# A change to a kernel

A Trainium2 kernel in raw Bass. Each change is traced through the code before it is run; then its result is given, and at the end why.

## The inputs

From the reference program:

~~~python
kernel_name = 'mk_gnn_preln_d4_gnn_r64_9f0d3f'
~~~

The reference program's inputs, by name, type and shape:

~~~text
x: float32 [50000, 128]
src: int32 [25000]
dst: int32 [25000]
edge_attr_16: float32 [25000, 16]
L0_gnn_Ws: float32 [5, 128, 128]
L0_gnn_Wes: float32 [5, 16, 128]
L0_gnn_a_srcs: float32 [5, 128]
L0_gnn_a_dsts: float32 [5, 128]
L0_gnn_a_edges: float32 [5, 128]
L0_gnn_biases: float32 [5, 128]
L0_gnn_mid_ws: float32 [3, 128, 128]
L1_gnn_W: float32 [128, 128]
L1_gnn_b_lin: float32 [128]
L1_gnn_alpha: float32 [1, 4, 64]
L1_gnn_bias: float32 [128]
L2_gnn_nbr_w: float32 [128, 128]
L2_gnn_self_w: float32 [128, 128]
L2_gnn_b: float32 [128]
L3_gnn_Ws0: float32 [128, 256]
L3_gnn_Wn0: float32 [128, 256]
L3_gnn_b0: float32 [256]
L3_gnn_Ws1: float32 [256, 256]
L3_gnn_Wn1: float32 [256, 256]
L3_gnn_b1: float32 [256]
L3_gnn_Ws2: float32 [256, 128]
L3_gnn_Wn2: float32 [256, 128]
L3_gnn_b2: float32 [128]
~~~

## The kernel

This version passes the check below. Parts that the changes do not touch are left out, as marked.

~~~python
import math
from contextlib import ExitStack
import concourse.bass as bass
from concourse import mybir
F32 = mybir.dt.float32
I32 = mybir.dt.int32
U8 = mybir.dt.uint8
ACT = mybir.ActivationFunctionType
ALU = mybir.AluOpType
AX = mybir.AxisListType.X
P = 128
D = 128
MAC = 512
K4 = MAC // P
# ... lines 15 to 50 left out
def spread_row(row, m):
    return chunk(row.rearrange("(a e) -> a e", a=1), m, MAC).broadcast_to([P, MAC])
def chunk(t, m, w):
    return t[:, m * w:(m + 1) * w] if isinstance(m, int) else t[:, bass.ds(m * w, w)]
class Dims:
    def __init__(self, n, e):
# ... lines 57 to 61 left out
        self.ET, self.EP, self.QP = 4 * self.EM, MAC * self.EM, 2 * self.EM
# ... lines 63 to 70 left out
def prepare_edges(nc, c, src, dst, ea):
    d, S = c.d, Signals(nc, "edges")
    QP, ET, E, NP = d.QP, d.ET, d.E, d.NP
    qf, rem = E // 256, E % 256
    n1 = (E - 1) // 256
    with ExitStack() as st:
        def sb(name, shape, dt=F32):
            return st.enter_context(nc.sbuf_tensor(f"{S.tag}_{name}", shape, dt))
# ... lines 79 to 87 left out
        ps = st.enter_context(nc.psum_tensor("pe_ps", [P, 8, 128], F32))
# ... lines 89 to 123 left out
        def _(v):
# ... lines 125 to 132 left out
            v.tensor_copy(dR[:], di[:]).then_inc(S("rows"), 1)
            v.wait_ge(S("rows"), 1)
# ... lines 135 to 166 left out
            for j in range(2):
                v.tensor_copy(c.dstF[:, j::2], ps[:, j, 0:QP])
                v.tensor_copy(c.srcF[:, j::2], ps[:, 2 + j, 0:QP])
                last = v.tensor_copy(c.canonI[:, j::2], ps[:, 4 + j, 0:QP])
            last.then_inc(S("cols"), 1)
            v.wait_ge(S("cols"), 1)
# ... lines 173 to 175 left out
            v.tensor_copy(c.wholeF[:], ps[0:4, 6, 0:QP]).then_inc(S("wF"), 1)
            v.tensor_copy(c.wholeB[:], ps[0:4, 7, 0:QP]).then_inc(S("m6"), 1)
# ... lines 178 to 180 left out
        def _(pe):
            pe.wait_ge(S("ident"), 1)
            pe.wait_ge(S("rows"), 1)
            pe.wait_ge(S("c0"), 1)
            pe.wait_ge(S("canon_rows"), 1)
            for n, r in enumerate((dR, sR, t3)):
                for j in range(2):
                    last = pe.transpose(ps[:, 2 * n + j, 0:QP], r[0:QP, j * P:(j + 1) * P], c.ident[0:QP, 0:QP])
            last.then_inc(S("columns"), 1)
            pe.wait_ge(S("whole"), 1)
            pe.wait_ge(S("cols"), 1)
            pe.transpose(ps[0:4, 6, 0:QP], wf[0:QP, :], c.ident[0:QP, 0:QP])
            pe.transpose(ps[0:4, 7, 0:QP], wb[0:QP, :], c.ident[0:QP, 0:QP]).then_inc(S("chains"), 1)
    S.end()
def prepare_weights(nc, c, w):
    d, S = c.d, Signals(nc, "weights")
    QP, EL_ROWS = d.QP, 256
    qf, rem = d.E // 256, d.E % 256
    with ExitStack() as st:
        def sb(name, shape, dt=F32):
            return st.enter_context(nc.sbuf_tensor(f"{S.tag}_{name}", shape, dt))
# ... lines 202 to 215 left out
        ps = st.enter_context(nc.psum_tensor("w_ps", [P, 512], F32))
# ... lines 217 to 260 left out
        def _(v):
# ... lines 262 to 312 left out
            v.tensor_scalar(c.bm[:], ps[:, 0:3], 1.0 - ALPHA, None, ALU.mult).then_inc(S("bm"), 1)
        @block.tensor
        def _(pe):
# ... lines 316 to 324 left out
            for i in range(3):
                last = pe.matmul(ps[:, i:i + 1], c.M[:, i, :], bcol[:, i:i + 1], start=True, stop=True)
# ... lines 327 to 332 left out
class Norm:
    def __init__(self, st, nc, S, name, par):
        def sb(n, shape):
            return [st.enter_context(nc.sbuf_tensor(f"{S.tag}_{name}_{n}{i}", shape, F32)) for i in range(par)]
        self.S, self.name = S, name
# ... lines 338 to 340 left out
        S, n = self.S, self.name
# ... lines 342 to 345 left out
        S, n = self.S, self.name
# ... lines 347 to 352 left out
        S, n = self.S, self.name
# ... lines 354 to 356 left out
        S, n = self.S, self.name
# ... lines 358 to 360 left out
        S, n = self.S, self.name
# ... lines 362 to 364 left out
        S, n = self.S, self.name
# ... lines 366 to 375 left out
        S, n = self.S, self.name
# ... lines 377 to 392 left out
FLY = 4
# ... lines 394 to 405 left out
def store_rows(sp, S, nm, n, table, g, b, buf, stores, name="st"):
    if isinstance(g, int) and g == nm - 1:
        before = (b - 1) % FLY
# ... lines 409 to 412 left out
    def __init__(self, st, nc, c, S, width=D):
        self.c, self.S = c, S
# ... lines 415 to 423 left out
        c, S, d = self.c, self.S, self.c.d
# ... lines 425 to 433 left out
        c, S, d = self.c, self.S, self.c.d
# ... lines 435 to 446 left out
        c, S, d = self.c, self.S, self.c.d
# ... lines 448 to 466 left out
def nodes_gat(nc, c, x):
    d, S = c.d, Signals(nc, "gatn")
    N, NM = d.N, d.NM
    with ExitStack() as st:
        def each(name, shape, dt=F32):
            return [st.enter_context(nc.sbuf_tensor(f"{S.tag}_{name}{i}", shape, dt)) for i in range(FLY)]
# ... lines 473 to 480 left out
        tmp = st.enter_context(nc.sbuf_tensor(f"{S.tag}_tmp", [P, d.ET], I32))
        jobs = PoolJobs(st, nc, c, S)
        ln0, ln1 = Norm(st, nc, S, "ln0", FLY), Norm(st, nc, S, "ln1", FLY)
        psR = [st.enter_context(nc.psum_tensor(f"{S.tag}_psR{i}", [P, MAC], F32)) for i in range(FLY)]
# ... lines 485 to 532 left out
        def _(v):
# ... lines 534 to 561 left out
            def body(gb, ahead, after):
# ... lines 563 to 578 left out
                for g, b in gb:
                    v.wait_ge(S("rows5"), g + 1)
                    v.tensor_tensor(hp[5][b][:, :, 0:D], k4(psR[b]), row(c.blin[:, 0:D]), ALU.add)
# ... lines 582 to 593 left out
        def _(act):
            act.sem_inc(S("rows_free"), FLY)
            act.sem_inc(S("hp0_free"), FLY)
            def copies(gb, out, src, ready, done):
                for g, b in gb:
                    act.wait_ge(S(ready), g + 1)
                    act.activation(out[b][:], src[b][:], ACT.Copy).then_inc(S(done), 1)
            def row_copy(g, b, l):
                act.wait_ge(S(f"rows{l}"), g + 1)
                act.activation(hp[l][b][:, :, 0:D], k4(psR[b]), ACT.Copy)
                act.activation(hp[l][b][:, :, D:D + 2], ext(psT[b], 2), ACT.Copy).then_inc(S(f"hp{l}"), 1)
# ... lines 605 to 655 left out
        def _(pe):
            def project(g, b, src, w, n, done):
                for k in range(K4):
                    pe.matmul(k4(psR[b])[:, k, :], src[b][:, k * P:(k + 1) * P], w[:, 0:D], start=True, stop=True)
# ... lines 660 to 676 left out
            def body(gb, ahead, after):
                for l in (1, 2, 3):
# ... lines 679 to 688 left out
                    for g, b in gb:
                        pe.wait_ge(S(f"z{l}"), g + 1)
                        project(g, b, x0T if l == 1 else hT[l - 1], c.W0[:, l, :], 2, f"rows{l}")
# ... lines 692 to 712 left out
class Runs:
    def __init__(self, st, nc, c, S):
        self.c, self.S = c, S
# ... lines 716 to 721 left out
        S = self.S
# ... lines 723 to 733 left out
    def vector(self, v, name, kind, heads, out, vals):
        S, q = self.S, self.c.d.QP
        cont, whole, run, ends, init, op0, op1 = self.parts(kind)
        a = cont[0:q, 0:heads, :].rearrange("q h j -> q (h j)")
        o, x = out[0:q].rearrange("q h j -> q (h j)"), vals[0:q].rearrange("q h j -> q (h j)")
        if kind == "spread":
            v.tensor_tensor_scan(o[:, ::-1], a[:, ::-1], x[:, ::-1], init, op0, op1).then_inc(S(name + "_y"), 1)
            v.wait_ge(S(name + "_end"), 1)
            v.tensor_tensor_scan(ends[0:heads, 0:q][:, ::-1], whole[0:heads, :][:, ::-1], self.psE[0:heads, 0:q][:, ::-1],
                                 init, op0, op1).then_inc(S(name + "_c"), 1)
        else:
            v.tensor_tensor_scan(o, a, x, init, op0, op1).then_inc(S(name + "_y"), 1)
            v.wait_ge(S(name + "_end"), 1)
            v.tensor_tensor_scan(ends[0:heads, 1:q + 1], whole[0:heads, :], self.psE[0:heads, 0:q],
                                 init, op0, op1).then_inc(S(name + "_c"), 1)
        v.wait_ge(S(name + "_carry"), 1)
        for h in range(heads):
# ... lines 751 to 754 left out
    def tensor(self, pe, name, kind, heads, out):
        S, q, c = self.S, self.c.d.QP, self.c
# ... lines 757 to 759 left out
        pe.transpose(self.psE[0:heads, 0:q], out[0:q, 0:heads, edge], c.ident[0:q, 0:q]).then_inc(S(name + "_end"), 1)
        pe.wait_ge(S(name + "_c"), 1)
        carried = ends[0:heads, 1:q + 1] if kind == "spread" else ends[0:heads, 0:q]
        pe.transpose(self.psC[0:q, 0:heads], carried, c.ident[0:heads, 0:heads]).then_inc(S(name + "_carry"), 1)
def edge_degrees(nc, c):
    d, S = c.d, Signals(nc, "degrees")
    q = d.QP
    with ExitStack() as st:
        def sb(name, h=1):
            return st.enter_context(nc.sbuf_tensor(f"{S.tag}_{name}", [P, h, 256], F32))
        one, deg, dl, deg_all, inv = sb("one"), sb("deg"), sb("dl"), sb("deg_all"), sb("inv")
        esum = [sb(f"esum{l}") for l in range(5)]
        runs = Runs(st, nc, c, S)
        ps = st.enter_context(nc.psum_tensor(f"{S.tag}_ps", [P, 2, P], F32))
        block = st.enter_context(nc.Block())
        @block.vector
        def _(v):
            runs.start(v)
            v.memset(one[:], 1.0).then_inc(S("one"), 1)
            v.wait_ge(S("one"), 1)
            runs.vector(v, "deg", "sum", 1, deg, one)
            v.tensor_tensor(dl[0:q, 0, :], deg[0:q, 0, :], c.last[0:q], ALU.mult).then_inc(S("dl"), 1)
            v.wait_ge(S("dl"), 1)
            runs.vector(v, "deg_all", "spread", 1, deg_all, dl)
            v.reciprocal(inv[0:q], deg_all[0:q]).then_inc(S("inv"), 1)
            v.wait_ge(S("inv"), 1)
            for l in range(5):
                runs.vector(v, f"esum{l}", "sum", 1, esum[l], c.EL[:, l:l + 1, :])
                v.tensor_tensor(c.loopEL[0:q, l, :], esum[l][0:q, 0, :], inv[0:q, 0, :], ALU.mult).then_inc(S("loop"), 1)
            v.wait_ge(S("inv_cols"), 1)
            for j in range(2):
                last = v.tensor_copy(c.invdeg[:, j::2], ps[:, j, 0:q])
            last.then_inc(S("invdeg"), 1)
        @block.tensor
        def _(pe):
            runs.tensor(pe, "deg", "sum", 1, deg)
            runs.tensor(pe, "deg_all", "spread", 1, deg_all)
            for l in range(5):
                runs.tensor(pe, f"esum{l}", "sum", 1, esum[l])
            pe.wait_ge(S("inv"), 1)
            for j in range(2):
                last = pe.transpose(ps[:, j, 0:q], inv[0:q, 0, j * P:(j + 1) * P], c.ident[0:q, 0:q])
            last.then_inc(S("inv_cols"), 1)
    S.end()
# ... lines 804 to 809 stand in the diff
        for k in range(K4):
            pool.indirect_dma_start(out=rows[:, m * K4 + k, :], out_offset=None, in_=table,
                                    in_offset=bass.IndirectOffsetOnAxis(ap=column(idx, m, k), axis=0)
                                    ).then_inc(S(f"slot{m // d.U}"), 16)
def first_own_rows(nc, c):
    d, S = c.d, Signals(nc, "hp0d")
    block = nc.Block()
    rows = source_rows(c, 0)
    own = c.HP[0][d.N:, :].rearrange("(m p k) f -> p m (k f)", p=P, k=K4)
    w = c.TW[0]
    with block as block:
        @block.gpsimd
        def _(pool):
            gather_rows(pool, c, S, c.HP[0][0:d.N, :], c.idxD, rows)
        @block.sync
        def _(sp):
            for j in range(d.EM // d.U):
                sp.wait_ge(S(f"slot{j}"), d.U * 64)
                sp.dma_start(own[:, j * d.U:(j + 1) * d.U, :],
                             c.G[:, j * d.U * K4 * w:(j + 1) * d.U * K4 * w].rearrange("p (m f) -> p m f", f=K4 * w)).then_inc(S("own_out"), 16)
            sp.wait_ge(S("own_out"), 16 * (d.EM // d.U))
        @block.vector
        def _(v):
# ... lines 833 to 840 stand in the diff
    parts = range(0, total, 64)
    for g in parts:
        n = min(64, total - g)
        sp.dma_start(c.NS.rearrange("(p a) f -> p a f", p=P)[:, g:g + n, :],
                     c.zero[:].rearrange("p (a f) -> p a f", a=1).broadcast_to([P, n, D])).then_inc(S("sums_clear"), 16)
    sp.wait_ge(S("sums_clear"), 16 * len(parts))
def gather_sources(nc, c, l):
    d, S = c.d, Signals(nc, f"src{l}")
    with nc.Block() as block:
        if l == 0:
            @block.sync
            def _(sp):
                clear_sums(sp, c, S)
        @block.gpsimd
        def _(pool):
            gather_rows(pool, c, S, c.HP[l], c.idxS, source_rows(c, l))
            for j in range(d.EM // d.U):
                pool.wait_ge(S(f"slot{j}"), d.U * 64)
                pool.sem_inc(S("pool_pass"), 1)
    S.end()
def attention(nc, c, l):
    d, S = c.d, Signals(nc, f"att{l}")
    H = 4 if l == 5 else 1
    q = d.QP
    with ExitStack() as st:
        def sb(name):
            return st.enter_context(nc.sbuf_tensor(f"{S.tag}_{name}", [P, H, 256], F32))
        s, sf, u, y, z = sb("s"), sb("sf"), sb("u"), sb("y"), sb("z")
        runs = Runs(st, nc, c, S)
        psS, psD, psL = (st.enter_context(nc.psum_tensor(f"{S.tag}_ps{n}", [P, H * 2, P], F32)) for n in "SDL")
        if H == 1:
            pad = st.enter_context(nc.psum_tensor(f"{S.tag}_pad", [P, 2, P], F32))
        block = st.enter_context(nc.Block())
        def rowsv(p):
            return p[0:q].rearrange("q (h j) e -> q h (j e)", h=H)
        def heads(t):
            return t[0:q].unsqueeze(1).broadcast_to([q, H, 256])
        def cols(t):
# ... lines 879 to 885 stand in the diff
                last.then_inc(S("turned"), 1)
            runs.tensor(pe, "d_all", "spread", H, z)
            runs.tensor(pe, "m", "max", H, y)
            runs.tensor(pe, "m_all", "spread", H, z)
            runs.tensor(pe, "den", "sum", H, y)
            runs.tensor(pe, "den_all", "spread", H, z)
            for ps, t in ((psS, s), (psD, sf)):
                pe.wait_ge(S("weights"), 1)
                for h in range(H):
                    for j in range(2):
                        last = pe.transpose(ps[:, h * 2 + j, 0:q], t[0:q, h, j * P:(j + 1) * P], c.ident[0:q, 0:q])
                last.then_inc(S("turned_back"), 1)
        @block.scalar
        def _(act):
            act.wait_ge(S("s_less"), 1)
            act.activation(s[0:q], s[0:q], ACT.Exp).then_inc(S("exp"), 1)
            act.wait_ge(S("sf_less"), 1)
            act.activation(sf[0:q], sf[0:q], ACT.Exp).then_inc(S("exp"), 1)
        @block.vector
        def _(v):
            n = [0]
            def then(ins):
                n[0] += 1
                ins.then_inc(S("step"), 1)
                v.wait_ge(S("step"), n[0])
            runs.start(v)
            v.wait_ge(S("turned"), 3)
            then(v.tensor_tensor(u[0:q], rowsv(psD), heads(c.last), ALU.mult))
            runs.vector(v, "d_all", "spread", H, z, u)
            then(v.tensor_tensor(s[0:q], z[0:q], rowsv(psS), ALU.add))
            then(v.tensor_tensor(sf[0:q], rowsv(psL), heads(c.negLast), ALU.add))
            then(v.tensor_tensor(sf[0:q], sf[0:q], rowsv(psD), ALU.add))
            if H == 1:
# ... lines 919 to 923 left out
            runs.vector(v, "m", "max", H, y, u)
            then(v.tensor_tensor(u[0:q], y[0:q], heads(c.last), ALU.mult))
            runs.vector(v, "m_all", "spread", H, z, u)
# ... lines 927 to 930 left out
            runs.vector(v, "den", "sum", H, y, u)
            then(v.tensor_tensor(u[0:q], y[0:q], heads(c.last), ALU.mult))
            runs.vector(v, "den_all", "spread", H, z, u)
# ... lines 934 to 937 left out
            for ps, t in ((psS, c.AL), (psD, c.AF)):
                for h in range(H):
                    for j in range(2):
                        v.tensor_copy(cols(t)[:, j::2, h], ps[:, h * 2 + j, 0:q])
# ... lines 942 to 954 left out
def gat_messages(nc, c, l):
    d, S = c.d, Signals(nc, f"msg{l}")
    H = 4 if l == 5 else 1
    TW = c.TW[l]
    with ExitStack() as st:
        def two(name, shape, dt=F32):
            return [st.enter_context(nc.sbuf_tensor(f"{S.tag}_{name}{i}", shape, dt)) for i in range(2)]
        def bank(name, shape):
            return [st.enter_context(nc.psum_tensor(f"{S.tag}_{name}{i}", shape, F32)) for i in range(2)]
# ... lines 964 to 968 left out
        rows = two("rows", [P, K4, D + 8])
        G = source_rows(c, l)
        scrap = two("scrap", [P, 1])
        psA, psM, psR = bank("psA", [P, MAC]), bank("psM", [P, MAC]), bank("psR", [P, K4, 256])
# ... lines 973 to 976 left out
        extra_used = "mixed" if l < 4 else "projected" if l == 4 else "x_sum"
# ... lines 978 to 981 left out
        def own_rows(eng, g, b):
            loaded(eng, "hd", g, b)
            eng.wait_ge(S("msg"), g + 1)
            eng.tensor_tensor(hw[b][:].rearrange("p (a f) -> p a f", f=D // H),
                              hd[b][:, :, 0:D].rearrange("p k (h f) -> p k h f", h=H) if H > 1 else hd[b][:, :, 0:D],
                              chunk(c.AF, g, K4 * H).unsqueeze(2).broadcast_to([P, K4 * H, D // H]),
                              ALU.mult).then_inc(S("hw"), 1)
        @block.sync
        def _(sp):
# ... lines 991 to 1002 left out
            def body(m, pars, ahead):
                early(m + 2, ahead)
                for b in pars:
                    g = m + b
                    if 1 <= l <= 3:
                        fetch("extra", extra[b][:], chunk(c.X0T, g, MAC), extra_used, g, b)
# ... lines 1009 to 1015 left out
        def _(pool):
            def weigh(m, pars):
                for b in pars:
                    g = m + b
                    pool.wait_ge(S("msg"), g + 1)
                    src = G[:, bass.ds(g * K4, K4), 0:D] if not isinstance(g, int) else G[:, g * K4:(g + 1) * K4, 0:D]
                    pool.tensor_tensor(gw[b][:].rearrange("p (a f) -> p a f", f=D // H),
                                       src.rearrange("p k (h f) -> p k h f", h=H) if H > 1 else src,
                                       chunk(c.AL, g, K4 * H).unsqueeze(2).broadcast_to([P, K4 * H, D // H]),
                                       ALU.mult).then_inc(S("gw"), 1)
                    if l < 5:
                        own_rows(pool, g, b)
            def body(m, pars, ahead):
                weigh(m + 2, ahead)
                if l == 5:
                    for b in pars:
                        g = m + b
                        pool.wait_ge(S("x_sum"), g + 3)
                        pool.wait_ge(S(f"put{b}"), (g - b) * 32 + 16)
                        pool.sem_inc(S("pool_pass"), 1)
                        for k in range(K4):
                            pool.indirect_dma_start(out=c.X2, out_offset=bass.IndirectOffsetOnAxis(ap=column(c.canonI, g, k), axis=0),
                                                    in_=mix[b][:, k * P:(k + 1) * P], in_offset=None, bounds_check=d.N - 1,
                                                    oob_is_err=False).then_inc(S(f"put{b}"), 16)
            if l == 5:
                for b in range(2):
                    pool.dma_start(scrap[b][:], c.ident[:, 0:1]).then_inc(S(f"put{b}"), 16)
            weigh(0, tuple(range(min(2, d.EM))))
            (pairs_ahead_in_line if l == 5 else pairs_ahead)(pool, d.EM, body)
            if l == 5:
                for b in range(2):
                    pool.wait_ge(S(f"put{b}"), 16 + 64 * ((d.EM + 1 - b) // 2))
        @block.vector
        def _(v):
            v.sem_inc(S("hw"), 2)
            v.sem_inc(S("agg"), 1)
            if l:
# ... lines 1053 to 1059 stand in the diff
                    g = m + b
# ... lines 1061 to 1066 stand in the diff
                if l == 5:
                    for b in ahead:
                        own_rows(v, m + 2 + b, b)
                for b in pars:
                    g = m + b
                    if 1 <= l:
# ... lines 1073 to 1078 stand in the diff
                        v.scalar_tensor_tensor(out=mix[b][:], in0=agg[b][:], scalar=1.0 - ALPHA, in1=extra[b][:],
                                               op0=ALU.mult, op1=ALU.add).then_inc(S("mixed"), 1)
                    else:
                        v.wait_ge(S("turned"), g + 1)
                        bias = c.b4row if l == 4 else c.b5row
                        if l == 4:
                            v.wait_ge(S(f"x_out{b}"), (g - b) * 8 + 16)
                        else:
                            v.wait_ge(S(f"put{b}"), (g - b) * 32 + 16)
# ... lines 1088 to 1093 stand in the diff
                        v.wait_ge(S("x0"), g + 3)
                        v.wait_ge(S(f"x0_out{b}"), (g - b) * 8 + 16)
                        v.tensor_scalar(mix[b][:], hT[b][:], ALPHA, None, ALU.mult).then_inc(S("x0s"), 1)
                if 1 <= l <= 3:
                    for b in pars:
                        g = m + b
                        v.wait_ge(S("z"), g + 1)
                        v.scalar_tensor_tensor(out=hT[b][:], in0=z[b][:], scalar=0.01, in1=z[b][:],
                                               op0=ALU.mult, op1=ALU.max).then_inc(S("hT"), 1)
# ... lines 1103 to 1109 stand in the diff
                        v.wait_ge(S("projected"), g + 3)
# ... lines 1111 to 1124 stand in the diff
            carry(0, tuple(range(min(2, d.EM))))
            pairs_ahead(v, d.EM, body)
        @block.scalar
        def _(act):
            for b in range(2):
# ... lines 1130 to 1140 stand in the diff
                        g = m + b
                        act.wait_ge(S("mid"), g + 1)
                        act.activation(z[b][:], psM[b][:], ACT.Identity, bias=c.bm[:, l - 1:l]).then_inc(S("z"), 1)
                if l == 4:
                    for b in pars:
                        g = m + b
                        act.wait_ge(S("x_sum"), g + 3)
                        act.dma_start(edge_rows(c.XD, g), k4(mix[b])).then_inc(S(f"x_out{b}"), 16)
                    for b in pars:
                        ln.root(act, b, m + b)
                    for b in pars:
                        ln.apply(act, b, m + b, k4(z[b]), k4(mix[b]), S("r"))
                    for b in pars:
                        g = m + b
                        act.wait_ge(S("rT_ps"), g + 1)
                        act.activation(hT[b][:], psM[b][:], ACT.Copy).then_inc(S("hT"), 1)
                if l < 4:
# ... lines 1158 to 1166 stand in the diff
                        act.wait_ge(S("rows"), g + 1)
                        act.dma_start(edge_rows(c.HP[l + 1][d.N:, :], g), rows[b][:, :, 0:NW]).then_inc(S(f"rows_out{b}"), 16)
            pairs_ahead(act, d.EM, body)
            for b in range(2):
                for name in (["x0_out"] if l == 0 else ["x_out"] if l == 4 else []) + (["rows_out"] if l < 5 else []):
                    act.wait_ge(S(f"{name}{b}"), 16 + 16 * ((d.EM + 1 - b) // 2))
        @block.tensor
        def _(pe):
            pe.sem_inc(S("msg"), 2)
            if l < 5:
                pe.sem_inc(S("projected"), 2)
            def sums(m, pars):
                for b in pars:
                    g = m + b
                    pe.wait_ge(S("gw"), g + 1)
                    pe.wait_ge(S("hw"), g + 3)
                    pe.wait_ge(S("agg"), g + 1)
                    for k in range(K4):
                        col = slice(k * P, (k + 1) * P)
                        pe.matmul(psA[b][:, col], gw[b][:, col], c.ident[:], is_transpose=True, start=True, stop=False)
# ... lines 1187 to 1192 stand in the diff
                        pe.wait_ge(S("mixed"), g + 3)
                        pe.matmul(psM[b][:], c.M[:, l - 1, :], mix[b][:], start=True, stop=True).then_inc(S("mid"), 1)
                if l >= 4:
                    for b in pars:
# ... lines 1197 to 1203 stand in the diff
                        pe.wait_ge(S("r"), g + 1)
                        turn(pe, psM[b], k4(z[b]), c.ident[:], S("rT_ps"))
                if l < 5:
# ... lines 1207 to 1212 stand in the diff
    S.end()
def singly(body):
    return lambda m, pars: [body(m, (b,)) for b in pars]
def sum_by_source(nc, c):
    d, S = c.d, Signals(nc, "bysrc")
    with ExitStack() as st:
        def two(name, shape, dt=F32):
            return [st.enter_context(nc.sbuf_tensor(f"{S.tag}_{name}{i}", shape, dt)) for i in range(2)]
        x, r, rows = two("x", [P, K4, D]), two("r", [P, K4, D]), two("rows", [P, K4, D])
        sbc, same = two("sbc", [P, MAC]), two("same", [P, K4, MAC])
        upper = st.enter_context(nc.sbuf_tensor(f"{S.tag}_upper", [P, MAC], F32))
        spareI = st.enter_context(nc.sbuf_tensor(f"{S.tag}_spareI", [P, d.EM, K4], I32))
        spareF, none = (st.enter_context(nc.sbuf_tensor(f"{S.tag}_{n}", [P, d.ET], F32)) for n in ("spareF", "none"))
        junk, dup, off = two("junk", [P, K4, MAC]), two("dup", [P, K4]), two("off", [P, K4])
        scrap = st.enter_context(nc.sbuf_tensor(f"{S.tag}_scrap", [P, K4 + 1], F32))
        ln = Norm(st, nc, S, "ln", 2)
        ps = [st.enter_context(nc.psum_tensor(f"{S.tag}_ps{i}", [P, K4, D], F32)) for i in range(2)]
        block = st.enter_context(nc.Block())
        @block.gpsimd
        def _(pool):
            def gathers(g, b):
                pool.wait_ge(S("r"), g + 1)
                pool.sem_inc(S("pool_pass"), 1)
                for k in range(K4):
                    pool.indirect_dma_start(out=x[b][:, k, :], out_offset=None, in_=c.X2,
                                            in_offset=bass.IndirectOffsetOnAxis(ap=column(c.idxD, g, k), axis=0)
                                            ).then_inc(S(f"slot{b}"), 16)
            def adds(g, b):
                pool.wait_ge(S("acc"), g + 1)
                pool.wait_ge(S("summed"), g + 1)
                pool.wait_ge(S("put"), g * 64 + 80)
                pool.sem_inc(S("pool_pass"), 1)
                for k in range(K4):
                    pool.indirect_dma_start(out=c.NS, out_offset=bass.IndirectOffsetOnAxis(ap=column(c.accI, g, k), axis=0),
                                            in_=rows[b][:, k, :], in_offset=None, bounds_check=d.NP + MAC - 1,
# ... lines 1248 to 1263 left out
        def _(sp):
            def body(m, pars):
                for b in pars:
# ... lines 1267 to 1269 left out
                    sp.dma_start(sbc[b][:], chunk(c.srcRow.rearrange("(a e) -> a e", a=1), g, MAC).broadcast_to([P, MAC])).then_inc(S(f"s_in{b}"), 16)
            pairs(sp, d.EM, singly(body))
        @block.vector
        def _(v):
            v.sem_inc(S("same"), 2)
            v.sem_inc(S("sbc_used"), 2)
            def body(m, pars):
# ... lines 1277 to 1283 left out
                for b in pars:
# ... lines 1285 to 1292 left out
                    v.scalar_tensor_tensor(out=off[b][:], in0=dup[b][:], scalar=0.5, in1=chunk(none, g, K4),
                                           op0=ALU.is_gt, op1=ALU.max).then_inc(S("off"), 1)
                    v.wait_ge(S("off"), g + 1)
                    v.tensor_tensor(dup[b][:], off[b][:], chunk(spareF, g, K4), ALU.mult).then_inc(S("away"), 1)
                    v.wait_ge(S("away"), g + 1)
                    v.tensor_tensor(chunk(c.accI, g, K4), dup[b][:], chunk(c.srcF, g, K4), ALU.add).then_inc(S("acc"), 1)
# ... lines 1299 to 1308 left out
        def _(act):
            act.sem_inc(S("r"), 2)
            def body(m, pars):
# ... lines 1312 to 1316 left out
                for b in pars:
# ... lines 1318 to 1320 left out
                    act.activation(rows[b][:], ps[b][:], ACT.Copy).then_inc(S("summed"), 1)
            pairs(act, d.EM, singly(body))
        @block.tensor
        def _(pe):
            pe.sem_inc(S("summing"), 2)
            def body(m, pars):
                for b in pars:
# ... lines 1328 to 1331 left out
                    for k in range(K4):
                        for e in range(K4):
                            last = pe.matmul(ps[b][:, k, :], same[b][:, e, k * P:(k + 1) * P], r[b][:, e, :],
# ... lines 1335 to 1343 left out
def nodes_sage(nc, c, out):
    d, S = c.d, Signals(nc, "sagen")
    N, NM = d.N, d.NM
    with ExitStack() as st:
        def each(name, shape, dt=F32):
            return [st.enter_context(nc.sbuf_tensor(f"{S.tag}_{name}{i}", shape, dt)) for i in range(FLY)]
# ... lines 1350 to 1355 left out
        psA = [st.enter_context(nc.psum_tensor(f"{S.tag}_psA{i}", [P, MAC], F32)) for i in range(FLY)]
        psB = [st.enter_context(nc.psum_tensor(f"{S.tag}_psB{i}", [P, MAC], F32)) for i in range(FLY)]
        ps = (psA, psB)
# ... lines 1359 to 1377 left out
        def _(sp):
# ... lines 1379 to 1400 left out
            def body(gb, ahead, after):
                table(gb, 1, "h0row", hrow[0], c.H[0][0:N, :], 3, "st")
                load(after, True)
                front_out(ahead)
                table(gb, 2, "h1row", hrow[1], c.H[1][0:N, :], 3, "st")
# ... lines 1406 to 1471 left out
        def _(act):
            act.sem_inc(S("rows_free"), FLY)
            act.sem_inc(S("front_free"), FLY)
            def copies(gb, out_, src, ready, done):
                for g, b in gb:
                    act.wait_ge(S(ready), g + 1)
                    act.activation(out_[b][:], src[b][:], ACT.Copy).then_inc(S(done), 1)
# ... lines 1479 to 1494 left out
            def hidden(g, b, s):
                act.wait_ge(S(f"hid{s}"), g + 1)
                for o in range(2):
                    last = act.activation(hT[o][b][:], ps[o][b][:], ACT.Relu, bias=c.bcol[s][:, o:o + 1])
# ... lines 1499 to 1521 left out
        def _(pe):
# ... lines 1523 to 1541 left out
            def turned_back(gb, s):
                for g, b in gb:
                    pe.wait_ge(S(f"relu{s}"), g + 1)
                    for o in range(2):
                        for k in range(K4):
                            last = pe.transpose(k4(ps[o][b])[:, k, :], hT[o][b][:, k * P:(k + 1) * P], c.ident[:])
                    last.then_inc(S(f"back{s}"), 1)
            def body(gb, ahead, after):
                for g, b in gb:
                    pe.wait_ge(S("r3T"), g + 1)
                    pe.wait_ge(S("fa"), g + 1)
                    for o in range(2):
                        last = pe.matmul(ps[o][b][:], c.Ws[0][:, 0, o * P:(o + 1) * P], r3T[b][:], start=True, stop=True)
# ... lines 1555 to 1557 left out
                for g, b in gb:
# ... lines 1559 to 1561 left out
                    for o in range(2):
                        for f in range(2):
                            last = pe.matmul(ps[o][b][:], c.Ws[1][:, f, o * P:(o + 1) * P], hT[f][b][:], start=(f == 0), stop=(f == 1))
# ... lines 1565 to 1578 left out
def sage_edges(nc, c, s, out):
    d, S = c.d, Signals(nc, f"sage{s}")
    FI, FO = (1, 2, 2)[s], (2, 2, 1)[s]
    table = (c.R3, c.H[0], c.H[1])[s]
    with ExitStack() as st:
        def two(name, shape, dt=F32):
            return [st.enter_context(nc.sbuf_tensor(f"{S.tag}_{name}{i}", shape, dt)) for i in range(2)]
        def bank(name):
            return [st.enter_context(nc.psum_tensor(f"{S.tag}_{name}{i}", [P, MAC], F32)) for i in range(2)]
        ring, gw = two("ring", [P, K4, FI * D]), two("gw", [P, K4, FI * D])
        srcI = st.enter_context(nc.sbuf_tensor(f"{S.tag}_srcI", [P, d.ET], I32))
        carried = two("carried", [P, MAC], U8)
        agg = [two(f"agg{f}_", [P, MAC]) for f in range(FI)]
        own = [two(f"own{f}_", [P, MAC]) for f in range(FI)]
        hd, xd = two("hd", [P, K4, D]), two("xd", [P, K4, D])
        new = [two(f"new{o}_", [P, MAC]) for o in range(FO)]
        rows = two("rows", [P, K4, FO * D])
# ... lines 1596 to 1598 left out
        made = "rows" if s < 2 else "result"
# ... lines 1600 to 1605 left out
        def _(pool):
# ... lines 1607 to 1623 left out
            def scatters(m, pars):
                for b in pars if s == 2 else ():
# ... lines 1626 to 1629 left out
                    for k in range(K4):
                        pool.indirect_dma_start(out=out, out_offset=bass.IndirectOffsetOnAxis(ap=column(c.canonI, g, k), axis=0),
                                                in_=rows[b][:, k, :], in_offset=None, bounds_check=d.N - 1,
# ... lines 1633 to 1649 left out
        def _(sp):
# ... lines 1651 to 1657 left out
            def body(m, pars, ahead):
                for b in pars:
                    g = m + b
                    if s:
                        for f in range(2):
                            fetch(f"own{f}_", own[f][b][:], chunk(c.HT[s - 1][f * P:(f + 1) * P, :], g, MAC), "dense", g, b)
# ... lines 1664 to 1682 left out
        def _(v):
# ... lines 1684 to 1691 left out
            def weigh(m, pars):
                for b in pars:
                    g = m + b
                    v.wait_ge(S(f"slot{b}"), (g - b) * 32 + 64)
                    v.wait_ge(S("sums"), g + 1)
                    v.tensor_tensor(gw[b][:], ring[b][:], chunk(c.invdeg, g, K4).unsqueeze(2).broadcast_to([P, K4, FI * D]),
                                    ALU.mult).then_inc(S("gw"), 1)
            def carry(m, pars):
                for b in pars:
                    g = m + b
                    loaded(v, "carried", g, b)
                    v.wait_ge(S("sums"), g + 3)
                    v.wait_ge(S("agg"), g + 2)
                    for f in range(FI):
                        last = v.tensor_tensor_scan(agg[f][b][:], carried[b][:], psA[f][b][:], agg[f][1 - b][:, MAC - 1:MAC],
                                                    ALU.mult, ALU.add)
                    last.then_inc(S("agg"), 1)
            def result(m, pars):
                for b in pars:
                    g = m + b
                    v.wait_ge(S("back"), g + 1)
                    if s < 2:
                        v.wait_ge(S(f"rows_out{b}"), (g - b) * 8 + 16)
                        for o in range(2):
                            last = v.tensor_copy(rows[b][:, :, o * D:(o + 1) * D], k4(psO[o][b]))
                        last.then_inc(S("rows"), 1)
                    else:
                        loaded(v, "xd", g, b)
                        v.wait_ge(S(f"put{b}"), (g - b) * 32 + 16)
                        v.tensor_tensor(rows[b][:], k4(psO[0][b]), xd[b][:], ALU.add).then_inc(S("result"), 1)
            def body(m, pars, ahead):
# ... lines 1723 to 1725 left out
                carry(m + 2, ahead)
# ... lines 1727 to 1729 left out
            carry(0, lead)
            pairs_ahead(v, d.EM, body)
        @block.scalar
        def _(act):
# ... lines 1734 to 1737 left out
            def own_rows(m, pars):
                for b in pars if s == 0 else ():
                    act.wait_ge(S("own_turned"), m + b + 3)
                    act.activation(own[0][b][:], psA[1][b][:], ACT.Copy).then_inc(S("own"), 1)
            def body(m, pars, ahead):
# ... lines 1743 to 1750 left out
                if s < 2:
                    for b in pars:
                        g = m + b
                        act.wait_ge(S("new"), (g + 1) * FO)
                        for o in range(2):
                            act.dma_start(chunk(c.HT[s][o * P:(o + 1) * P, :], g, MAC), new[o][b][:]).then_inc(S(f"new_out{o}_{b}"), 16)
                    for b in pars:
                        g = m + b
                        act.wait_ge(S("rows"), g + 3)
                        act.dma_start(edge_rows(c.H[s][d.N:, :], g), rows[b][:]).then_inc(S(f"rows_out{b}"), 16)
# ... lines 1761 to 1766 left out
        def _(pe):
            pe.sem_inc(S("sums"), 2)
# ... lines 1769 to 1771 left out
            def sums(m, pars):
                for b in pars:
                    g = m + b
                    pe.wait_ge(S("gw"), g + 3)
                    pe.wait_ge(S("agg"), g + 1)
                    for f in range(FI):
                        for k in range(K4):
                            col = slice(k * P, (k + 1) * P)
                            last = pe.transpose(psA[f][b][:, col], gw[b][:, k, f * D:(f + 1) * D], c.ident[:])
                    last.then_inc(S("sums"), 1)
                    if s == 0:
                        pe.wait_ge(S(f"slot_dst{b}"), (g - b) * 32 + 64)
                        turn(pe, psA[1][b], hd[b], c.ident[:], S("own_turned"))
# ... lines 1785 to 1792 left out
            def body(m, pars, ahead):
                for b in pars:
                    g = m + b
                    if s == 0:
                        pe.wait_ge(S("own"), g + 1)
# ... lines 1798 to 1802 left out
                    for o in range(FO):
                        for f in range(FI):
                            col = slice(o * P, (o + 1) * P)
                            pe.matmul(psO[o][b][:], c.Ws[s][:, f, col], own[f][b][:], start=(f == 0), stop=False)
# ... lines 1807 to 1810 left out
                sums(m + 2, ahead)
                if s < 2:
                    turned_back(m, pars)
            sums(0, lead)
            pairs_ahead(pe, d.EM, body)
    S.end()
class Context:
    pass
def graph_kernel(nc, w, out):
    c = Context()
    c.d = d = Dims(w["x"].shape[0], w["src"].shape[0])
    rows = d.N + d.EP
    c.TW = [D + 2] * 5 + [D + 8]
    with ExitStack() as st:
        def sb(name, shape, dt=F32):
            return st.enter_context(nc.sbuf_tensor(name, shape, dt))
        def dram(name, shape, dt=F32):
            return nc.dram_tensor(name, shape, dt).ap()
        c.HP = [dram(f"hp_table{l}", (rows, c.TW[l])) for l in range(6)]
        c.X2 = dram("x2_table", (d.N, D))
        c.X3, c.R3 = dram("x3_table", (d.N, D)), dram("r3_table", (d.N, D))
        c.H = [dram(f"hidden_table{i}", (rows, 2 * D)) for i in range(2)]
        c.NS = dram("sum_by_src", (d.NP + MAC, D))
        c.POS = dram("slot_table", (d.NP, 1), I32)
        c.goesOn, c.srcRow = dram("goes_on_row", (d.EP,), U8), dram("src_row", (d.EP,))
        c.XD = dram("x_of_dst", (d.EP, D))
        c.X0T = dram("x0_of_dst_T", (P, d.EP))
        c.HT = [dram("h1_of_dst_T", (2 * P, d.EP)), dram("h2_of_dst_T", (2 * P, d.EP))]
        c.ident, c.zero = sb("ident", [P, P]), sb("zero", [P, D])
        c.contF, c.contB, c.negF = sb("contF", [P, 4, 256]), sb("contB", [P, 4, 256]), sb("negF", [P, 4, 256])
        c.runF, c.runB, c.negRunF = sb("runF", [P, 256]), sb("runB", [P, 256]), sb("negRunF", [P, 256])
        c.last, c.negLast = sb("last", [P, 256]), sb("negLast", [P, 256])
        c.wholeF, c.wholeB, c.negWholeF = sb("wholeF", [4, d.QP]), sb("wholeB", [4, d.QP]), sb("negWholeF", [4, d.QP])
# ... lines 1844 to 1850 stand in the diff
        c.b0col, c.bm = sb("b0col", [P, 1]), sb("bm", [P, 3])
        c.W2n, c.W2s, c.b2nrow = sb("W2n", [P, D]), sb("W2s", [P, D]), sb("b2nrow", [P, D])
        c.Ws = [sb("Ws0", [P, 1, 256]), sb("Ws1", [P, 2, 256]), sb("Ws2", [P, 2, D])]
        c.Wn = [sb("Wn0", [P, 1, 256]), sb("Wn1", [P, 2, 256]), sb("Wn2", [P, 2, D])]
        c.bcol = [sb("bcol0", [P, 2]), sb("bcol1", [P, 2]), sb("bcol2", [P, 1])]
        c.b3row = sb("b3row", [P, D])
        Signals.kept = [st.enter_context(nc.semaphore(f"soft_dma{i}")) for i in range(12)]
        prepare_edges(nc, c, w["src"], w["dst"], w["edge_attr_16"])
        with nc.sbuf_tensor("alpha_M", [P, 3, D], F32) as c.AM, nc.sbuf_tensor("W_M", [P, 3, D], F32) as c.WM:
            prepare_weights(nc, c, w)
            nodes_gat(nc, c, w["x"])
        edge_degrees(nc, c)
        with nc.sbuf_tensor("source_rows", [P, d.ET * (D + 8)], F32) as c.G:
            first_own_rows(nc, c)
            for l in range(6):
                gather_sources(nc, c, l)
                attention(nc, c, l)
                gat_messages(nc, c, l)
        sum_by_source(nc, c)
        nodes_sage(nc, c, out)
        for s in range(3):
            sage_edges(nc, c, s, out)
def kernel(**inputs):
    import numpy as _np
    import concourse.bacc as _bacc
    from concourse import mybir as _mybir
    from concourse.bass_utils import run_bass_kernel_spmd as _run
    nc = _bacc.Bacc("TRN2", target_bir_lowering=False, num_devices=1)
    arrays, w = {}, {}
    for name in inputs:
        a = _np.ascontiguousarray(inputs[name])
        arrays[f"in_{name}_dram"] = a
        w[name] = nc.dram_tensor(f"in_{name}_dram", a.shape, _mybir.dt.from_np(a.dtype), kind="ExternalInput").ap()
# ... lines 1884 to 1887 left out
~~~

## The check

Each version is built for the chip and then run in the instruction-level simulator with its race detector on. The run must end, and the outputs must be finite and agree with the reference within bounds. A version can fail by a data race, a semaphore race, a deadlock, NaN or inf, wrong values, a read of memory that it has not written, or a refusal by the build. The simulator fills memory that was never written with NaN and refuses most reads of bytes that still belong to an earlier tile. The race detector takes semaphore waits and drains, with what follows from them, as order. Queue order serves between TensorE's matmuls and transposes, except in the row-tile case below; on another engine it does not order a compute instruction's write after an earlier compute instruction's read, whatever the distance. It also counts as data races, when nothing orders them, two engines on one PSUM bank and 32-partition quadrant, reads included; two matmuls from different row tiles of one tiling mode into one bank and quadrant; and two Pool instructions in which different Q7 cores both read or both write the same 16 partitions, the cores being counted from each operand's start partition. A wait on an engine's compute instruction covers its earlier compute instructions. Most reads of SBUF or PSUM bytes last written under another tensor's name are refused, padding included.

## Change 1, to the kernel above

~~~diff
--- before.py
+++ after.py
@@ -804,6 +804,8 @@
 def source_rows(c, l):
     w = c.TW[l]
     return c.G[:, 0:c.d.ET * w].rearrange("p (t f) -> p t f", f=w)
+def own_scores(c, heads):
+    return c.own[:, 0:c.d.ET * 2 * heads].rearrange("p (t h) -> p t h", h=2 * heads)
 def gather_rows(pool, c, S, table, idx, rows):
     d = c.d
     for m in range(d.EM):
@@ -833,8 +835,7 @@
             for j in range(d.EM // d.U):
                 v.wait_ge(S(f"slot{j}"), d.U * 64)
                 t = slice(j * d.U * K4, (j + 1) * d.U * K4)
-                v.tensor_copy(c.SL[:, t], rows[:, t, D])
-                v.tensor_copy(c.SD[:, t], rows[:, t, D + 1])
+                v.tensor_copy(own_scores(c, 1)[:, t, :], rows[:, t, D:D + 2])
     S.end()
 def clear_sums(sp, c, S):
     total = c.d.NP // P + K4
@@ -879,7 +880,8 @@
             return t[:, 0:d.ET * H].rearrange("p (t h) -> p t h", h=H)
         @block.tensor
         def _(pe):
-            for ps, t in ((psD, cols(c.SD)), (psS, source_rows(c, l)[:, :, D:D + H]), (psL, cols(c.SL))):
+            own = own_scores(c, H)
+            for ps, t in ((psD, own[:, :, H:2 * H]), (psS, source_rows(c, l)[:, :, D:D + H]), (psL, own[:, :, 0:H])):
                 for h in range(H):
                     for j in range(2):
                         last = pe.transpose(ps[0:q, h * 2 + j, :], t[:, j::2, h], c.ident[:])
@@ -1053,7 +1055,7 @@
                 v.sem_inc(S("mixed" if l < 4 else "x_sum"), 2)
             else:
                 v.sem_inc(S("x0"), 2)
-            v.sem_inc(S("cols"), 2)
+                v.sem_inc(S("x0s"), 2)
             v.memset(agg[1][:, MAC - 1:MAC], 0.0).then_inc(S("agg"), 1)
             def carry(m, pars):
                 for b in pars:
@@ -1061,6 +1063,8 @@
                     loaded(v, "carried", g, b)
                     v.wait_ge(S("msg"), g + 3)
                     v.wait_ge(S("agg"), g + 2)
+                    if l < 4:
+                        v.wait_ge(S("mixed" if l else "x0"), g + 1)
                     v.tensor_tensor_scan(agg[b][:], carried[b][:], psA[b][:], agg[1 - b][:, MAC - 1:MAC],
                                          ALU.mult, ALU.add).then_inc(S("agg"), 1)
             def body(m, pars, ahead):
@@ -1073,6 +1077,8 @@
                         loaded(v, "extra", g, b)
                     if l == 0:
                         v.wait_ge(S("agg"), g + 3)
+                        v.wait_ge(S("x0s"), g + 1)
+                        v.wait_ge(S("rows_read"), g + 1)
                         v.tensor_scalar(hT[b][:], agg[b][:], c.b0col[:], None, ALU.add).then_inc(S("x0"), 1)
                     elif l < 4:
                         v.wait_ge(S("agg"), g + 3)
@@ -1088,6 +1094,8 @@
                         v.tensor_tensor(k4(mix[b]), k4(psM[b]), bias[:].unsqueeze(1).broadcast_to([P, K4, D]), ALU.add).then_inc(S("x_bias"), 1)
                         v.wait_ge(S("x_bias"), g + 1)
                         v.tensor_tensor(mix[b][:], mix[b][:], extra[b][:], ALU.add).then_inc(S("x_sum"), 1)
+                if l < 4:
+                    carry(m + 2, ahead)
                 if l == 0:
                     for b in pars:
                         g = m + b
@@ -1103,7 +1111,8 @@
                 if l == 4:
                     v.wait_ge(S("x_sum"), m + pars[-1] + 3)
                     ln.vector(v, [(m + b, b) for b in pars], [k4(t) for t in mix])
-                carry(m + 2, ahead)
+                if l >= 4:
+                    carry(m + 2, ahead)
                 if l == 4:
                     for b in pars:
                         g = m + b
@@ -1111,14 +1120,11 @@
                         v.wait_ge(S(f"rows_out{b}"), (g - b) * 8 + 16)
                         v.tensor_tensor(rows[b][:], psR[b][:, :, 0:D + 8], c.blin[:].unsqueeze(1).broadcast_to([P, K4, D + 8]),
                                         ALU.add).then_inc(S("rows"), 1)
-                if l < 5:
-                    HN = 4 if l == 4 else 1
+                if l == 4:
                     for b in pars:
                         g = m + b
                         v.wait_ge(S("rows"), g + 1)
-                        v.tensor_copy(chunk(c.SL, g, K4 * HN).rearrange("p (k h) -> p k h", h=HN), rows[b][:, :, D:D + HN])
-                        v.tensor_copy(chunk(c.SD, g, K4 * HN).rearrange("p (k h) -> p k h", h=HN),
-                                      rows[b][:, :, D + HN:D + 2 * HN]).then_inc(S("cols"), 1)
+                        v.tensor_copy(chunk(c.own, g, K4 * 8).rearrange("p (k h) -> p k h", h=8), rows[b][:, :, D:D + 8])
             if l == 5:
                 for b in range(min(2, d.EM)):
                     own_rows(v, b, b)
@@ -1130,11 +1136,13 @@
                 for name in (["x0_out"] if l == 0 else ["x_out"] if l == 4 else []) + (["rows_out"] if l < 5 else []):
                     act.dma_start(scrap[b][:], c.ident[:, 0:1]).then_inc(S(f"{name}{b}"), 16)
                     act.wait_ge(S(f"{name}{b}"), 16)
+            if l < 4:
+                act.sem_inc(S("rows_read"), 2)
             def body(m, pars, ahead):
                 if l == 0:
                     for b in pars:
                         g = m + b
-                        act.wait_ge(S("x0s"), g + 1)
+                        act.wait_ge(S("x0s"), g + 3)
                         act.dma_start(chunk(c.X0T, g, MAC), mix[b][:]).then_inc(S(f"x0_out{b}"), 16)
                 if 1 <= l <= 3:
                     for b in pars:
@@ -1158,9 +1166,10 @@
                     for b in pars:
                         g = m + b
                         act.wait_ge(S("projected"), g + 3)
-                        act.wait_ge(S("cols"), g + 1)
                         act.wait_ge(S(f"rows_out{b}"), (g - b) * 8 + 16)
                         act.activation(rows[b][:, :, 0:NW], psR[b][:, :, 0:NW], ACT.Copy).then_inc(S("rows"), 1)
+                        act.activation(chunk(c.own, g, K4 * 2).rearrange("p (k h) -> p k h", h=2), psR[b][:, :, D:D + 2],
+                                       ACT.Copy).then_inc(S("rows_read"), 1)
                 if l < 5:
                     for b in pars:
                         g = m + b
@@ -1187,6 +1196,8 @@
                         last = pe.matmul(psA[b][:, col], hw[b][:, col], c.ident[:], is_transpose=True, start=False, stop=True)
                     last.then_inc(S("msg"), 1)
             def body(m, pars, ahead):
+                if l < 4:
+                    sums(m + 2, ahead)
                 if 1 <= l <= 3:
                     for b in pars:
                         g = m + b
@@ -1197,7 +1208,7 @@
                         g = m + b
                         pe.wait_ge(S("agg"), g + 3)
                         turn_back(pe, k4(psM[b]), agg[b], c.ident[:], S("turned"))
-                sums(m + 2, ahead)
+                    sums(m + 2, ahead)
                 if l == 4:
                     for b in pars:
                         g = m + b
@@ -1207,6 +1218,8 @@
                     for b in pars:
                         g = m + b
                         pe.wait_ge(S("hT" if l else "x0"), g + (1 if l else 3))
+                        if l < 4:
+                            pe.wait_ge(S("rows_read"), g + 1)
                         rows_of(pe, psR[b], hT[b], W_next, S("projected"))
             sums(0, tuple(range(min(2, d.EM))))
             pairs_ahead(pe, d.EM, body)
@@ -1844,7 +1857,8 @@
         c.EL, c.loopEL = sb("EL", [P, 5, 256]), sb("loopEL", [P, 5, 256])
         c.dstF, c.srcF, c.invdeg = sb("dstF", [P, d.ET]), sb("srcF", [P, d.ET]), sb("invdeg", [P, d.ET])
         c.canonI, c.idxD, c.idxS, c.accI, c.slotI = (sb(n, [P, d.ET], I32) for n in ("canonI", "idxD", "idxS", "accI", "slotI"))
-        c.SD, c.SL, c.AL, c.AF = (sb(n, [P, d.ET * 4]) for n in ("score_dst", "score_self", "alpha", "alpha_self"))
+        c.own = sb("own_scores", [P, d.ET * 8])
+        c.AL, c.AF = (sb(n, [P, d.ET * 4]) for n in ("alpha", "alpha_self"))
         c.W0, c.W5 = sb("W0", [P, 5, D + 2]), sb("W5", [P, D + 8])
         c.M = sb("M", [P, 3, D])
         c.b0row, c.b4row, c.b5row, c.blin = sb("b0row", [P, D]), sb("b4row", [P, D]), sb("b5row", [P, D]), sb("blin", [P, D + 8])
~~~

### Trace

1. The hunks in order:
- `own_scores` is a new view `[P, ET, 2*heads]` of `c.own`.
- `first_own_rows` replaces two copies to SL/SD with one copy of `rows[:, t, D:D+2]`.
- `attention` takes psD from `own[:, :, H:2H]` and psL from `own[:, :, 0:H]`.
- Vector loses the `cols` seed; for l == 0 it seeds `x0s` by 2.
- `carry` gains a wait on `mixed`/`x0` for l < 4.
- The x0 step gains waits on `x0s` and `rows_read`.
- `carry(m + 2)` moves earlier for l < 4 and stays in place for l >= 4.
- The score copy on vector remains only for l == 4, writes `c.own`, and has no increment.
- ACT seeds `rows_read` by 2, waits `x0s` at g+3, drops the `cols` wait, and adds an own-score activation from psR.
- PE runs `sums(m + 2)` first for l < 4, inside `if l >= 4` otherwise, and waits on `rows_read` before `rows_of`.
- SBUF: SD and SL (ET*4 words each) become `own` (ET*8 words), so there is no growth.

2. Layout. Old SL was column D and SD column D+1 with H=1; with four heads, SL was D:D+4 and SD D+4:D+8. `own` for H=1 holds D, D+1 at h=0,1; attention reads psL from 0:1 and psD from 1:2. For H=4 the l==4 copy writes `chunk(c.own, g, K4 * 8)`, and attention at l=5 views the same bytes as `own_scores(c, 4)`. For l < 4, `chunk(c.own, g, K4 * 2)` covers words 8g..8g+7, which is t=4g..4g+3 with two words each. `t[:, j::2, h]` gives ET/2 = 2*EM = QP columns, as the PSUM row length P or fewer rows require: shape [128, q] transposed into [q, 128]. It matches.

3. Who writes `own` before attention reads it? At l=0, `first_own_rows` writes t slices over all j, under the name `own_scores`. At l=1..4, ACT in layer l-1 writes every g. At l=5, vector in layer 4 writes every g. Each writer sits in a block that ends before the next `attention` block. No reader of `own` is printed in `gat_messages`, so writing it there overwrites nothing still needed.

4. Semaphore counts. `agg` begins at 1+1=2 and scan g leaves g+3. `msg` begins at 2 and sums g leaves g+3. `x0`, `mixed`, `x0s`, `rows_read` begin at 2 and stage g leaves g+3. Carry 0 and 1 in the prologue need `mixed`/`x0` of 1 and 2, met by the seed. Carry 2 needs 3, the step of g=0, issued just before in body 0. Each semaphore is fed by one engine in order, so no wait can be met by a different increment.

5. Does the earlier carry overwrite agg too soon? Scan g writes agg[b], last read by the mixed/x0 step of g-2 and by scan g-1. The former is closed by `v.wait_ge(S("mixed" if l else "x0"), g + 1)`, the latter by `agg` at g+2. For l >= 4, the reader is PE's `turn_back`; PE `sums(m+2)` still follows it, and carry waits `msg` g+3, whose increment covers the earlier PE work.

6. Does the earlier `sums(m+2)` overwrite psA under a scan? It waits `agg` at g+1; for g=2 that is 3, scan 0 done. psA[1-b] lies in another bank: psA and psM tiles are 2 KiB each, psR 4 KiB each, eight banks in all.

7. Deadlock at l < 4. Body 0: PE sums(2) needs gw 3 and hw 5 from pool's `weigh(2)`, which needs `msg` 3 = sums 0, done in the prologue, and scan 0, also in the prologue. Vector: mixed/x0 of 0,1, then carry(2) waits `msg` 5 from sums(2), which PE issues first. PE then does mid(0) after `mixed` 3. ACT z, vector hT, PE `rows_of`, ACT copies follow. At l=0 x0(2) needs `x0s` 3 (vector's own body 0) and `rows_read` 3 (ACT body 0), which needs `projected` 3 from PE `rows_of(0)`; that needs `x0` 3. The chain goes backward in g only. The last body has `ahead` empty or short, and only drops steps.

8. Removed waits on vector: `rows` at g+1 for l < 4. What did it protect? hT[b] is rewritten while PE may still read it in `rows_of(g-2)`. For l=0 the new `rows_read` g+1 follows ACT's wait on `projected` of g-2. For l=1..3 vector waits `z` g+1; z(g) follows `mid`(g), which PE issues after `rows_of(g-2)`, and TensorE matmuls complete in program order by the Trainium skill's PSUM page. Closed. At l=0 the vector reader of hT (mix scaling) is closed by `x0s` at g+1.

9. Removed wait on ACT: `cols` g+1. Could z[b] be overwritten while vector reads it in hT(g-2)? ACT waits `mid`(g); PE waited `mixed` g+3 first; vector issues mixed(g) after hT(g-2), and a wait on it covers the earlier instruction. Ordered. psM[b] is likewise free: PE's earlier `rows_of(g-2)` waited `hT`, which followed `z`. mix[b] at l=1..3: vector waited `z`(g-2), hence `mid` had read it. rows[b] at l < 4 no longer has a vector reader; ACT still waits `rows_out`.

10. psR. ACT reads it twice; the second activation increments `rows_read`, covering the first. PE `rows_of(g)` waits `rows_read` g+1, the reads of g-2. ACT reads psR[b] after `projected` g+3. No engine shares the bank. PSUM reads by ACT into fp32 SBUF are legal.

11. l == 4: the copy out of rows[b] has no increment. Does the tensor_tensor writing rows[b] at g+2 follow that read by more than queue order? In the next body vector issues the bias add with `x_bias` and waits `x_bias` g+1, after the copy and before the rows write. A wait on that later vector instruction covers the copy. The old `cols` wait was only in ACT's l < 4 part, so nothing else relied on it here.

12. The x0 DMA: `x0s` at g+3 fits the seed of 2; mix[b] is rewritten only after `x0_out` at (g-b)*8+16, for g=2 equal to 32 = 16 + 16. Consistent.

13. No fault remains in the printed lines. The riskiest access is the hT[b] rewrite without the old `rows` wait; `v.wait_ge(S("rows_read"), g + 1)` closes it at l=0, and the `mid`/`z` chain closes it at l=1..3. The forecast is a pass.

Verdict before the run: it passes the check (chance of passing: 88 in 100).

### Result

The version passed the check. It also gave the right result on a Trainium2 chip.

## Why change 1 passed

A near version failed with a data race:

~~~text
RaceCondition: Single-core race (core 0)
WRITE(msg0_z0) without proper synchronization with prior op READ(msg0_z0) which is DVE instruction #3215, but this WRITE is only synchronized with DVE instructions through #3213.
Prior Instruction I-7539 : DVE TensorScalarPtr wait:S[msg0_x0_out0]>=R[DVE_tmp_7536] out=[dt.float32@msg0_mix0_set:[[512, 128], [1, 512]]] in=[dt.float32@msg0_z0_set:[[512, 128], [1, 512]], 0.2] op0=AluOpType.mult reverse0=False op1=AluOpType.bypass reverse1=False apply_transpose=False is_tensor_scalar_addr=False is_scalar_tensor_tensor=False is_tensor_tensor_scan=False negate_second_output=False  update:S[msg0_x0s]++1
[cut]
~~~

From that version to this one:

~~~diff
--- before.py
+++ after.py
@@ -1056,4 +1056,5 @@
             else:
                 v.sem_inc(S("x0"), 2)
+                v.sem_inc(S("x0s"), 2)
             v.memset(agg[1][:, MAC - 1:MAC], 0.0).then_inc(S("agg"), 1)
             def carry(m, pars):
@@ -1077,4 +1078,6 @@
                     if l == 0:
                         v.wait_ge(S("agg"), g + 3)
+                        v.wait_ge(S("x0s"), g + 1)
+                        v.wait_ge(S("rows_read"), g + 1)
                         v.tensor_scalar(hT[b][:], agg[b][:], c.b0col[:], None, ALU.add).then_inc(S("x0"), 1)
                     elif l < 4:
@@ -1140,5 +1143,5 @@
                     for b in pars:
                         g = m + b
-                        act.wait_ge(S("x0s"), g + 1)
+                        act.wait_ge(S("x0s"), g + 3)
                         act.dma_start(chunk(c.X0T, g, MAC), mix[b][:]).then_inc(S(f"x0_out{b}"), 16)
                 if 1 <= l <= 3:
~~~

The easiest place to break was the rewrite of `hT[b]` at l = 0, after `carry(m + 2, ahead)` moved ahead of the mix scaling. In the kernel before the change, scan g+2 was issued after the scaling of stage g, so the `agg` wait of the next x0 step covered that read. Vector's `rows` wait, which the change removes at l < 4, covered it too, since ACT waited `x0s` before its copy into `rows`. After the move, the scan precedes the scaling, and `v.wait_ge(S("agg"), g + 3)` no longer reaches it. The added `v.wait_ge(S("x0s"), g + 1)`, with its seed of 2, does: for g = 2 it needs 3, which is scaling 0. ACT's wait becomes g + 3 to match the seed.

The near version lacks those lines. Its message gives the prior op as the DVE read of msg0_z0 that writes msg0_mix0 and updates `x0s`, so at l = 0 `hT` is stored under that z name. The write is likely the next x0 `tensor_scalar`; the message does not print it. Being synchronized through #3213 while the read is #3215 fits scan 2, scan 3, then scaling 0. The deciding rule is the check's: off TensorE, queue order does not order a compute instruction's write after an earlier compute instruction's read.

PE's read of `hT`, formerly covered by the vector's `rows` wait, is closed by `rows_read`. That wait also reaches the scaling, since ACT issues its copies after its `x0s` waits, so the runs do not tell the two added waits apart. A version without that line alone was not run.

The trace in hindsight. Step 8 decided it: "At l=0 the vector reader of hT (mix scaling) is closed by `x0s` at g+1". One omission: step 8 credits the removed `rows` wait only with protecting PE's read, but it also covered the scaling's read, through ACT's `x0s` wait; the other cover, the `agg` wait, was lost when `carry` moved ahead, and step 5 tested that move only for `agg`. The counts hold on recounting: `x0s` starts at 2 and scaling 0 makes 3, `x0_out` is 32 at g = 2, and the PSUM tiles fill 16 KiB, eight banks. That `hT` is z at l = 0 stands on left-out lines, and step 8 did not need it. The pass settles the doubts about `rows_read` and step 11's copy for the simulator.

To carry over. When an instruction that increments a semaphore is moved earlier on its engine, list the same-engine reads it used to follow: a wait for that increment no longer covers them, and an overwrite on a non-TensorE queue then needs another wait that covers them, or an explicit drain.
